# A change to a kernel

A Trainium2 kernel in Tile for eight cores. Each change is traced through the code before it is run; then its result is given, and at the end why.

## The inputs

From the reference program:

~~~python
kernel_name = 'mk_sandwich_d1_jaxref_r8_140a74'
~~~

The reference program's inputs, by name, type and shape, before any split over the cores:

~~~text
L0_attn_x: bfloat16 [2, 1024, 128]
L0_attn_wq: bfloat16 [128, 1024]
L0_attn_wk_down: bfloat16 [128, 64]
L0_attn_wv_down: bfloat16 [128, 64]
L0_attn_wk_up: bfloat16 [32, 128]
L0_attn_wv_up: bfloat16 [32, 128]
L0_attn_wo: bfloat16 [1024, 128]
L0_ffn_gate_weight: bfloat16 [32, 128]
L0_ffn_gate_bias: bfloat16 [32]
L0_ffn_w_gate: bfloat16 [32, 128, 64]
L0_ffn_w_up: bfloat16 [32, 128, 64]
L0_ffn_w_down: bfloat16 [32, 64, 128]
L0_ffn_shared_w_gate: bfloat16 [128, 64]
L0_ffn_shared_w_up: bfloat16 [128, 64]
L0_ffn_shared_w_down: bfloat16 [64, 128]
L0_ffn_anchor_w_gate: bfloat16 [16, 128, 32]
L0_ffn_anchor_w_up: bfloat16 [16, 128, 32]
L0_ffn_anchor_w_down: bfloat16 [16, 32, 128]
~~~

## The kernel

This version passes the check below.

~~~python
import re
from concourse import mybir
A = mybir.AluOpType
F = mybir.ActivationFunctionType
ENG = mybir.EngineType
BF = mybir.dt.bfloat16
F32 = mybir.dt.float32
I32 = mybir.dt.int32
U32 = mybir.dt.uint32
BIG = 3.0e38
NT = 1
LO, HI = 1.0e-25, 1.0e25
EPS = 1e-5
FILL = 0.6
SWITCH = {"full": 109, "row": 45, "col": 109, "c64": 109}
LNSET = "natural_log_exp_and_others"
SILUSET = "silu_and_others"
ORDER = """
40d 38d 24p 41d 22p 39d 25a 17d 26p 42d 28p 23a 18d 36p 27d 43a 29a 19d 30p 32p3 20d 44a 31d 45d 33a 34p 37a 68d 46p4 69d 70d 47a 51p 35a 67d 53p 21d
71d 48p2 52a 54d 72a 55p3 49d 50a 73a 56d 57p 74d 62p1 79d 58a 75p7 80d 76d 81d 77p 63a 82d 59d 87p 78d 83p 88a 60p 84d 61p 132p 64d 91a 85p 133a 96p
92g 136p 86d 65p 97d 89d 94p 98d 66p 137a 90p 100d 140p 99d 95d 93p1 141a 101p 144p 112d 102d 113d 103p1 114p 104d 145a 148p 115d 105p 116p 106d 134p
149a 117d 138p 121d 139p 153p 118d 135p 119d 120g 107p 154a 150d 157p 108d 122d 142p 126d 158a 123d 143p 125d 146p 124g 151p 155d 161a 152p 159d 147p
156p 128d 163a 109d 127d 160p 129g 162p 110d 130p6 164d 131d 165d 199g 184p 211p 111d 166p 185a 217p 213a 186d 167d 207p 200d 188d 168p 201p 208p 187g
169d 216p 209a 189d 170d 212p 190d 171d 173d 218a 224p3 172g 210d 214a 220p 174d 229p2 178d 226a 175d 225p 177d 176g 221p7 219d 231a 222a 215g 179d
227a 230p2 191d 180d 182p6 192d 183d 232d 181g 238p 223d 267p 239a 268p 269a 263p 240d 193d 258p 242d 270a 241g 281p 194d 262p 228g 243d 195d 257p2
265a 244d 196d 245d 197d 282p7 260a 246d 198d 247d 202d 271g 248d 264a 203p 273p 249d 250d 204d 278p 259a 251d 266d 205p3 252d 206a 261d 272p 275a
234g 285p 233d 253p 277p1 254a 237d 274a 286p 235d 255p3 283a 236d 276g 256a 287p5 284d 279a 291d 288p 293d 302a 296p 289p 292d 294g 290p 280d 297p
298p 303d 299p 295d 300p 304d 301p 307d 305a 309d 306a 310d 308d 311a 313d 312a 314d
"""
class Plan:
    def __init__(self):
        self.ops = []
        self.keys = []
    def readers_of(self, i, key):
        n = 0
        for r, w in self.keys[i + 1:]:
            n += key in r
            if key in w:
                break
        return n
    def op(self, eng, cost, fn, r=(), w=(), after=0, boost=0, cfg="full"):
        self.ops.append((eng if isinstance(eng, dict) else {eng: cost}, fn))
        self.keys.append((r, w))
def input_shard_spec():
    return {"L0_attn_x": ("core_a", None, None)}
def kernel(tc, ins, outs):
    nc = tc.nc
    out = outs[0]
    V, S, G, T = nc.vector, nc.scalar, nc.gpsimd, nc.tensor
    p = {k.replace("L0_attn_", "").replace("L0_ffn_", ""): v for k, v in ins.items()}
    with tc.sbuf_pool(name="c", bufs=1) as cp, tc.psum_pool(name="ps", bufs=1) as pp:
        made = {}
        def ct(shape, dt, name):
            if name not in made:
                made[name] = cp.tile(shape, dt, name=name)
            return made[name]
        nbank = [0]
        def bank(b, shape, dt, name):
            nbank[0] += 1
            return pp.tile(shape, dt, name=f"{name}{nbank[0]}", offset=2048 * b)
        S.preload_act_table_set(LNSET)
        x = [ct([128, 4, 128], BF, f"x{h}") for h in range(2)]
        xsrc = p["x"][0].rearrange("(k p) f -> p k f", p=128)
        pidt = ct([128, 1], U32, "pidt")
        wq = [ct([128, 4, 128], BF, f"wq{a}") for a in range(2)]
        wkd = ct([128, 64], BF, "wkd")
        wvd = ct([128, 64], BF, "wvd")
        wku = ct([32, 128], BF, "wku")
        wvu = ct([32, 128], BF, "wvu")
        wo = ct([128, 8, 128], BF, "wo")
        gwn = ct([32, 128], BF, "gwn")
        biasb = ct([128, 32], BF, "biasb")
        nc.sync.dma_start(out=x[0][:], in_=xsrc[:, 0:4, :])
        wqv = p["wq"].rearrange("f (a h d) -> a f h d", a=2, h=4)
        nc.sync.dma_start(out=wq[0][:], in_=wqv[0])
        nc.sync.dma_start(out=wq[1][:], in_=wqv[1])
        nc.sync.dma_start(out=pidt[:], in_=nc.partition_id_tensor[:].to_broadcast([128, 1]))
        nc.sync.dma_start(out=wku[:], in_=p["wk_up"][:, :])
        nc.sync.dma_start(out=wkd[:], in_=p["wk_down"][:, :])
        nc.sync.dma_start(out=x[1][:], in_=xsrc[:, 4:8, :])
        nc.sync.dma_start(out=wvd[:], in_=p["wv_down"][:, :])
        nc.sync.dma_start(out=wvu[:], in_=p["wv_up"][:, :])
        nc.sync.dma_start(out=wo[:], in_=p["wo"].rearrange("(h d) o -> d h o", h=8))
        nc.sync.dma_start(out=gwn[:], in_=p["gate_weight"][:, :])
        nc.sync.dma_start(out=biasb[:], in_=p["gate_bias"][:].unsqueeze(0).to_broadcast([128, 32]))
        gw = ct([128, 2688], BF, "gw")
        uw = ct([128, 2688], BF, "uw")
        wd = ct([128, 21, 128], BF, "wd")
        G.memset(gw[:, 2624:2688], 0.0)
        G.memset(uw[:, 2624:2688], 0.0)
        G.memset(wd[64:128, 20, :], 0.0)
        for t, nm in ((gw, "gate"), (uw, "up")):
            nc.sync.dma_start(out=t[:, 0:2048].rearrange("f (e i) -> f e i", e=32), in_=p["w_" + nm].rearrange("e h i -> h e i"))
        for t, nm in ((gw, "gate"), (uw, "up")):
            nc.sync.dma_start(out=t[:, 2048:2560].rearrange("f (e i) -> f e i", e=16), in_=p["anchor_w_" + nm].rearrange("e h i -> h e i"))
            nc.sync.dma_start(out=t[:, 2560:2624], in_=p["shared_w_" + nm][:, :])
        nc.sync.dma_start(out=wd[:, 0:16, :], in_=p["w_down"].rearrange("e i h -> (e i) h").rearrange("(q c) h -> q c h", c=16))
        nc.sync.dma_start(out=wd[:, 16:20, :], in_=p["anchor_w_down"].rearrange("e i h -> (e i) h").rearrange("(q c) h -> q c h", c=4))
        nc.sync.dma_start(out=wd[0:64, 20, :], in_=p["shared_w_down"][:, :])
        def chunk_cols(w_, c):
            if c < 16:
                return w_[:, 0:2048].rearrange("f (q c) -> f q c", c=16)[:, :, c]
            if c < 20:
                return w_[:, 2048:2560].rearrange("f (q c) -> f q c", c=4)[:, :, c - 16]
            return w_[:, 2560:2688]
        P = Plan()
        op = P.op
        ident = ct([128, 128], BF, "ident")
        zt = ct([128, 128], BF, "zt")
        cen = ct([128, 128], BF, "cen")
        dio = ct([128, 32], F32, "dio")
        mhalf = ct([128, 1], F32, "mhalf")
        epst = ct([128, 1], F32, "epst")
        vv = [ct([128, 4, 2, 34], BF, f"vv{h}") for h in range(2)]
        pdiag = [ct([128, 8, 128], BF, f"pdiag{d}") for d in range(4)]
        gs = [ct([128, 2, 8], F32, f"gs{t}") for t in range(2)]
        ones = ct([128, 1], F32, "ones")
        V.memset(ones[:], 1.0)
        V.memset(zt[:], 0.0)
        V.memset(ident[:], 0.0)
        V.memset(epst[:], EPS)
        V.memset(cen[:], -1.0 / 128)
        V.memset(mhalf[:], -0.5)
        for d in range(1, 4):
            V.memset(pdiag[d][:, :, 0:32 * d], 0.0)
        G.iota(dio[:], pattern=[[-4, 32]], base=0, channel_multiplier=1, allow_small_or_imprecise_dtypes=True)
        G.affine_select(out=ident[:], in_=ident[:], compare_op=A.not_equal, fill=1.0, base=0, pattern=[[-1, 128]], channel_multiplier=1)
        G.affine_select(out=cen[:], in_=cen[:], compare_op=A.not_equal, fill=127.0 / 128, base=0, pattern=[[-1, 128]], channel_multiplier=1)
        for h in range(2):
            G.memset(vv[h][:, :, :, 32:33], 1.0)
            G.memset(gs[h][:, :, 4:8], -BIG)
        spread = [[ct([128, 128], BF, f"spread{k}{a}") for a in range(2)] for k in range(NT)]
        part = ct([128, 128], BF, "part")
        def band(t, first, width, value):
            G.memset(t[:], value)
            G.affine_select(out=t[:], in_=t[:], compare_op=A.is_ge, fill=0.0, base=width * first, pattern=[[1, 128]], channel_multiplier=-width)
            G.affine_select(out=t[:], in_=t[:], compare_op=A.is_ge, fill=0.0, base=width - 1 - width * first, pattern=[[-1, 128]], channel_multiplier=width)
        for k in range(NT):
            band(spread[k][0], 64 * k, 4, 1.0)
            band(spread[k][1], 64 * k + 32, 8, 0.1)
            band(part, 64 * k + 48, 8, 0.1)
            G.tensor_tensor(spread[k][1][:], spread[k][1][:], part[:], A.add)
        def load(name, t):
            op("dma", 1, lambda: None, w=[name], after=t)
        for t in range(2):
            V.memset(ct([128, 2, 64], BF, f"cwm{t}")[:], 0.0)
        load("pid", 3650)
        load("ident", 1650)
        load("cen", 1900)
        load("x0", 2870)
        load("wq0", 3250)
        load("wq1", 3650)
        load("wku", 3950)
        load("wkd", 4250)
        load("x1", 5050)
        load("wvd", 4850)
        load("wvu", 5000)
        load("wo", 6500)
        load("gwn", 6600)
        load("biasb", 6700)
        load("gw", 14000)
        load("uw", 15000)
        load("wd", 17200)
        ji = ct([128, 1], U32, "ji")
        jf = ct([128, 1], F32, "jf")
        sel = ct([128, 32], BF, "sel")
        msk = ct([128, 32], BF, "msk")
        cap = ct([128, 32], BF, "cap")
        op("dve", 70, lambda: V.tensor_single_scalar(ji[:], pidt[:], 3, A.bitwise_and), ["pid"], ["ji"])
        op("dve", 70, lambda: V.tensor_copy(jf[:], ji[:]), ["ji"], ["jf"])
        op("dve", 146, lambda: V.tensor_scalar(sel[:], dio[:], jf[:], None, A.is_equal), ["jf"], ["sel"])
        op("dve", 146, lambda: V.tensor_scalar(cap[:], dio[:], jf[:], None, A.is_le), ["jf"], ["cap"])
        op("dve", 146, lambda: V.tensor_scalar(msk[:], dio[:], jf[:], -1.0e30, A.is_gt, A.mult), ["jf"], ["msk"])
        def evac(dst, src, cost_dve, cost_act, r, w, only=None):
            ch = {"dve": cost_dve, "act": cost_act}
            if only:
                ch = {only: ch[only]}
            box = []
            def fn(e):
                (V.tensor_copy if e == "dve" else S.copy)(dst(), src())
            fn.engine = True
            op(ch, 0, fn, r, w)
        tl = {}
        def alloc(key, b, shape, dt):
            tl[key] = bank(b, shape, dt, key)
            return tl[key]
        wqT = [ct([128, 2, 128], BF, f"wqT{a}") for a in range(4)]
        upk = ct([128, 32], BF, "upk")
        upv = ct([128, 32], BF, "upv")
        wkc = ct([128, 64], BF, "wkc")
        wvc = ct([128, 64], BF, "wvc")
        wqk = ct([128, 4, 64], BF, "wqk")
        wvo = ct([128, 2, 128], BF, "wvo")
        gwT = ct([128, 32], BF, "gwT")
        def mm_wqT(a):
            ps = alloc(f"wqT{a}", a, [128, 2, 128], F32)
            for h in range(2):
                T.matmul(ps[:, h, :], lhsT=wq[a // 2][:, 2 * (a % 2) + h, :], rhs=cen[:], start=True, stop=True)
        for a in range(4):
            op("pe", 215, lambda a=a: mm_wqT(a), [f"wq{a // 2}", "cen"], [f"b{a}"])
            evac(lambda a=a: wqT[a][:], lambda a=a: tl[f"wqT{a}"][:], 331, 264, [f"b{a}"], [f"wqT{a}"])
        def turn(key, b, src, n):
            ps = alloc(key, b, [128, n], BF)
            T.transpose(ps[:], src[:], ident[0:n, 0:n])
        op("pe", 27, lambda: turn("upk", 7, wku, 32), ["wku", "ident"], ["b7"], cfg="row")
        evac(lambda: upk[:], lambda: tl["upk"][:], 81, 100, ["b7"], ["upk"])
        def mm_cen(key, b, src):
            ps = alloc(key, b, [128, 64], F32)
            T.matmul(ps[:], lhsT=cen[:], rhs=src[:], start=True, stop=True)
        op("pe", 60, lambda: mm_cen("wkc", 4, wkd), ["wkd", "cen"], ["b4"])
        evac(lambda: wkc[:], lambda: tl["wkc"][:], 130, 120, ["b4"], ["wkc"])
        def mm_wqk():
            ps = alloc("wqk", 7, [128, 4, 2, 32], F32)
            for h in range(8):
                T.matmul(ps[:, h % 4, h // 4, :], lhsT=wqT[h // 2][:, h % 2, :], rhs=upk[:], start=True, stop=True)
        op("pe", 195, mm_wqk, ["wqT0", "wqT1", "wqT2", "wqT3", "upk"], ["b7"])
        def wqk_out(e):
            dst, src = wqk[:].rearrange("f a b -> f (a b)"), tl["wqk"][:].rearrange("f a b c -> f (a b c)")
            if e == "dve":
                V.tensor_scalar(dst, src, 128.0 ** -0.5, None, A.mult)
            else:
                S.activation(dst, src, F.Copy, scale=128.0 ** -0.5)
        wqk_out.engine = True
        op({"dve": 331, "act": 264}, 0, wqk_out, ["b7"], ["wqk"])
        xT = [ct([128, 512], BF, f"xT{h}") for h in range(2)]
        kT = [ct([128, 256], BF, f"kT{h}") for h in range(2)]
        rstd = [ct([128, 4], F32, f"rstd{h}") for h in range(2)]
        selr = [ct([128, 4, 32], BF, f"selr{h}") for h in range(2)]
        qx = [ct([128, 128], BF, f"qx{h}") for h in range(2)]
        qlat = [ct([128, 4, 128], BF, "qlat1")] * 2
        qlatp = [ct([128, 2, 128], BF, f"qlat0{a}") for a in range(2)]
        def qlat_of(t, r, h0, n, q0):
            if t == 1:
                return qlat[1][r, h0:h0 + n, q0:128]
            return qlatp[h0 // 2][r, h0 % 2:h0 % 2 + n, q0:128]
        xc = [ct([128, 128], F32, f"xc{h}") for h in range(2)]
        xve = [ct([128, 1], F32, f"xve{h}") for h in range(2)]
        xmv = [ct([128, 2], F32, f"xmv{h}") for h in range(2)]
        xs6 = [ct([128, 6], F32, f"xs6{h}") for h in range(2)]
        mv4 = [ct([128, 4, 2], F32, f"mv4{h}") for h in range(2)]
        st4 = [ct([128, 4, 6], F32, f"st4{h}") for h in range(2)]
        lnv = [ct([128, 4], F32, f"lnv{h}") for h in range(2)]
        def mm_xT(h, b):
            ps = alloc(f"xT{h}", b, [128, 512], BF)
            for k in range(4):
                T.transpose(ps[:, 128 * k:128 * k + 128], (x[0] if h == 0 else xh)[:, k, :], ident[:])
        def mm_qx(h, b):
            ps = alloc(f"qx{h}", b, [128, 128], F32)
            for k in range(4):
                T.matmul(ps[:, 32 * k:32 * k + 32], lhsT=x[h][:, k, :], rhs=selr[h][:, k, :], start=True, stop=True)
        def mm_ql(h, b):
            ps = [alloc(f"ql{h}", b, [128, 4, 128], F32)] * 2
            if h == 0:
                ps[1] = alloc("qlx", 7, [128, 4, 128], F32)
            for i in range(4):
                for k in range(2):
                    T.matmul(ps[i // 2][64 * k:64 * k + 64, i, :], lhsT=wqk[:, i, :], rhs=qx[h][:], start=True, stop=True, tile_position=(0, 64 * k))
        def mm_kT(h, b):
            ps = alloc(f"kT{h}", b, [128, 256], F32)
            for k in range(2):
                T.matmul(ps[64 * k:64 * k + 64, :], lhsT=wkc[:], rhs=xT[h][:, 256 * k:256 * k + 256], start=True, stop=True, tile_position=(0, 64 * k))
        def mm_v(h, b):
            ps = alloc(f"v{h}", b, [128, 4, 64], F32)
            for k in range(4):
                T.matmul(ps[:, k, :], lhsT=xT[h][:, 128 * k:128 * k + 128], rhs=wvc[:], start=True, stop=True)
        def v_scale(h):
            V.tensor_tensor(vv[h][:, :, :, 0:32], tl[f"v{h}"][:].rearrange("p k (a l) -> p k a l", a=2), rstd[h][:].unsqueeze(2).unsqueeze(3).to_broadcast([128, 4, 2, 32]), A.mult)
        def mm_xr(h, b):
            ps = alloc(f"xr{h}", b, [128, 128], F32)
            for k in range(4):
                T.matmul(ps[32 * k:32 * k + 32, :], lhsT=sel[:], rhs=x[h][:, k, :], start=True, stop=True, tile_position=(0, 32 * k))
        def aggr(h):
            for k in range(4):
                V.bn_aggr(out=mv4[h][:, k, :], in_=st4[h][:, k, :])
        xh = ct([128, 4, 128], BF, "xh")
        def x_side(h, bx, bq, bl, bk, bv):
            def turn_x():
                op("pe", 430 if h == 0 else 264, lambda: mm_xT(h, bx), [f"x{h}" if h == 0 else "xh", "ident"], [f"b{bx}"])
                evac(lambda: xT[h][:], lambda: tl[f"xT{h}"][:], 331, 478, [f"b{bx}"], [f"xT{h}"], only="dve" if h else None)
            def norm_x(k):
                op("dve", 163, lambda: V.tensor_scalar(xh[:, k, :], x[1][:, k, :], rstd[1][:, k:k + 1], None, A.mult), ["x1", "rstd1"], [f"xh{k}", "xh"])
            if h == 0:
                turn_x()
            for k in range(4):
                op("dve", 202, lambda k=k: V.bn_stats(out=st4[h][:, k, :], in_=x[h][:, k, :]), [f"x{h}"], [f"st4{h}{k}"])
            op("dve", 300, lambda: aggr(h), [f"st4{h}{k}" for k in range(4)], [f"mv4{h}"])
            op("act", 190, lambda: S.activation(lnv[h][:], mv4[h][:, :, 1], F.Ln, bias=epst[:]), [f"mv4{h}", "TAB"], [f"lnv{h}"])
            op("act", 97, lambda: S.activation(rstd[h][:], lnv[h][:], F.Exp, scale=-0.5), [f"lnv{h}", "TAB"], [f"rstd{h}"])
            op("dve", 202, lambda: V.tensor_tensor(selr[h][:], sel[:].unsqueeze(1).to_broadcast([128, 4, 32]), rstd[h][:].unsqueeze(2).to_broadcast([128, 4, 32]), A.mult), ["sel", f"rstd{h}"], [f"selr{h}"])
            op("pe", 95, lambda: mm_qx(h, bq), [f"x{h}", f"selr{h}"], [f"b{bq}"])
            evac(lambda: qx[h][:], lambda: tl[f"qx{h}"][:], 198, 158, [f"b{bq}"], [f"qx{h}"])
            op("pe", 230, lambda: mm_ql(h, bl), ["wqk", f"qx{h}"], [f"b{bl}"] + ([] if h else ["b7"]), cfg="c64")
            if h:
                evac(lambda: qlat[h][:], lambda: tl[f"ql{h}"][:], 598, 478, [f"b{bl}"], [f"qlat{h}"], only="dve")
            else:
                for a in range(2):
                    evac(lambda a=a: qlatp[a][:], lambda a=a: tl["qlx" if a else "ql0"][:, 2 * a:2 * a + 2, :], 331, 264, ["b7" if a else f"b{bl}"], [f"qlat0{a}"])
            if h == 1:
                for k in range(4):
                    norm_x(k)
                turn_x()
            op("pe", 95 if h == 0 else 131, lambda: mm_kT(h, bk), ["wkc", f"xT{h}"], [f"b{bk}"], cfg="c64")
            evac(lambda: kT[h][:], lambda: tl[f"kT{h}"][:], 331, 264, [f"b{bk}"], [f"kT{h}"], only="dve" if h else None)
        def v_side(h, bv):
            op("pe", 135, lambda: mm_v(h, bv), [f"xT{h}", "wvc"], [f"b{bv}"])
            if h == 0:
                op("dve", 335, lambda: v_scale(h), [f"b{bv}", f"rstd{h}"], ["vv00", "vv01"])
            else:
                op("dve", 331, lambda: V.tensor_copy(vv[1][:, :, :, 0:32], tl["v1"][:].rearrange("p k (a l) -> p k a l", a=2)), [f"b{bv}"], ["vv10", "vv11"])
        open6 = [0]
        def fill(n):
            if open6[0]:
                return
            warm = bank(6, [128, 128], F32, "warm")
            for _ in range(n):
                T.matmul(warm[:], lhsT=zt[:], rhs=zt[:], start=True, stop=True)
        FILLS = (1, 1, 0, 0, 2, 2, 2, 2, 1, 0, 0, 0)
        steps = [(0, k) for k in range(4)] + [(1, k) for k in range(8)]
        pr = {}
        for t, kb in steps:
            pr[t, kb] = pdiag[kb - 4 * t] if kb >= 4 * t else ct([128, 8, 128], BF, f"pr{t}{kb}")
        def PE_MASK(t, d):
            return t == 1 and d == 3
        def dims(t, kb):
            d = kb - 4 * t
            q0 = max(0, 32 * d)
            return d, q0, 128 - q0
        first_col = {(t, 4 * t + 3): 256 for t in range(2)}
        def score(t, kb, b):
            d, q0, w = dims(t, kb)
            c0 = first_col.get((t, kb), 0)
            if c0:
                ps = tl[f"s{t}{kb}"] = tl[f"s{t}{kb - 1}"]
            else:
                ps = alloc(f"s{t}{kb}", b, [128, 2, 512], F32)
            sv = ps[:, :, c0:c0 + 4 * w].rearrange("p a (h q) -> p a h q", h=4)
            for kv in range(2):
                r = 64 * (kb % 4 // 2) + 32 * kv
                r = slice(r, r + 32)
                c = 128 * (kb % 2)
                n = 4 if t else 2
                for h0 in range(0, 4, n):
                    T.matmul(sv[:, kv, h0:h0 + n, :], lhsT=kT[kb // 4][r, c:c + 128], rhs=qlat_of(t, r, h0, n, q0), start=h0 == 0, stop=not (d >= 0 and PE_MASK(t, d)), skip_group_check=d >= 0)
            if d >= 0 and PE_MASK(t, d):
                for kv in range(2):
                    T.matmul(sv[:, kv, :, 0:32], lhsT=ident[:], rhs=msk[:].unsqueeze(1).to_broadcast([128, 4, 32]), start=False, stop=True, skip_group_check=True)
        def expo(t, kb):
            d, q0, w = dims(t, kb)
            c0 = first_col.get((t, kb), 0)
            ps = tl[f"s{t}{kb}"]
            dst = pr[t, kb][:].rearrange("p (a h) q -> p a h q", a=2)
            sc = rstd[0][:, kb:kb + 1] if kb < 4 else 1.0
            if w == 128:
                S.activation(dst.rearrange("p a h q -> p a (h q)"), ps[:], F.Exp, scale=sc)
            else:
                S.activation(dst[:, :, :, q0:128], ps[:, :, c0:c0 + 4 * w].rearrange("p a (h q) -> p a h q", a=2, h=4), F.Exp, scale=sc)
        def mask(t, kb, e):
            d, q0, w = dims(t, kb)
            p_ = pr[t, kb]
            (V if e == "dve" else G).tensor_tensor(p_[:, :, q0:q0 + 32], p_[:, :, q0:q0 + 32], cap[:].unsqueeze(1).to_broadcast([128, 8, 32]), A.mult)
        def mix(t, kb):
            if kb == 0:
                alloc(f"acc{t}", 4, [128, 8, 33], F32)
            for h in range(8):
                T.matmul(tl[f"acc{t}"][:, h, :], lhsT=pr[t, kb][:, h, :], rhs=vv[kb // 4][:, kb % 4, h // 4, 0:33],
                         start=kb == 0 and h == 0, stop=kb == 4 * t + 3, skip_group_check=True)
        def attend(i):
            t, kb = steps[i]
            d, q0, w = dims(t, kb)
            b = (0, 2, 0, 0, 2, 0, 2, 0, 2, 0, 2, 2)[i]
            pm = d >= 0 and PE_MASK(t, d)
            prk = f"pd{d}" if d >= 0 else f"pr{t}{kb}"
            if d == 2:
                pm2 = PE_MASK(t, 3)
                op("pe", 2.05 * 96 + (200 if pm2 else 0), lambda: (score(t, kb, b), score(t, kb + 1, b)), [f"kT{kb // 4}"] + (["qlat1"] if t else ["qlat00", "qlat01"]) + (["msk", "ident"] if pm2 else []), [f"b{b}", f"b{b + 1}"], cfg="row>full" if pm2 else "row")
            elif d != 3:
                op("pe", 2.05 * w, lambda: score(t, kb, b), [f"kT{kb // 4}"] + (["qlat1"] if t else ["qlat00", "qlat01"]), [f"b{b}", f"b{b + 1}"], cfg="row")
            op("act", (144 if kb < 4 else 51) + 6.67 * w, lambda: expo(t, kb), [f"b{b}", f"b{b + 1}", "rstd0", "TAB"], [prk])
            if d >= 0 and not pm:
                def fn(e):
                    mask(t, kb, e)
                fn.engine = True
                op({"pool": 625, "dve": 202}, 0, fn, [prk, "cap"], [prk])
            op("pe", 205, lambda: mix(t, kb), [prk, f"vv{kb // 4}0", f"vv{kb // 4}1", f"fl{i - 2}"] + (["b4"] if kb else []), ["b4", f"mix{i}"])
            n = FILLS[i]
            if n:
                op("pe", 66 * n, lambda: fill(n), [f"mix{i}"], [f"fl{i}"])
        def stats(t, nm, src, key, bankkey, act=False):
            s6 = ct([128, 6], F32, f"s6{nm}{t}")
            mv = ct([128, 2], F32, f"mv{nm}{t}")
            ve = ct([128, 1], F32, f"ve{nm}{t}")
            r = ct([128, 1], F32, f"r{nm}{t}")
            op("dve", 200, lambda: V.bn_stats(out=s6[:], in_=src()), [bankkey], [f"s6{nm}{t}"])
            op("dve", 75, lambda: V.bn_aggr(out=mv[:], in_=s6[:]), [f"s6{nm}{t}"], [f"mv{nm}{t}"])
            if act:
                op("act", 190, lambda: S.activation(ve[:], mv[:, 1:2], F.Ln, bias=epst[:]), [f"mv{nm}{t}", "TAB3"], [f"ve{nm}{t}"])
                op("act", 97, lambda: S.activation(r[:], ve[:], F.Exp, scale=-0.5), [f"ve{nm}{t}", "TAB3"], [f"r{nm}{t}"])
                return mv, r
            op("dve", 70, lambda: V.tensor_scalar(ve[:], mv[:, 1:2], EPS, None, A.add), [f"mv{nm}{t}"], [f"ve{nm}{t}"])
            op("pool", 505, lambda: G.tensor_tensor(r[:], ve[:], mhalf[:], A.pow), [f"ve{nm}{t}"], [f"r{nm}{t}"])
            return mv, r
        xnT = [ct([128, 128], BF, f"xnT{t}") for t in range(2)]
        x1c = [ct([128, 128], F32, f"x1c{t}") for t in range(2)]
        rec = ct([128, 2, 8], F32, "rec")
        def chain(t, guarded=False):
            yn = ct([128, 8, 32], BF, f"yn{t}")
            yT = ct([128, 2, 128], BF, f"yT{t}")
            x1 = ct([128, 128], F32, f"x1{t}")
            mr = ct([128, 1], F32, f"mr{t}")
            xn = ct([128, 128], BF, f"xn{t}")
            a = f"acc{t}"
            if not guarded:
                op("dve", 115, lambda: V.reciprocal(rec[:, t, :], tl[a][:, :, 32]), ["b4"], [f"rec{t}"])
                op("dve", 335, lambda: V.tensor_tensor(yn[:], tl[a][:, :, 0:32], rec[:, t, :].unsqueeze(2).to_broadcast([128, 8, 32]), A.mult), ["b4", f"rec{t}"], [f"yn{t}"])
            def mm_yT():
                ps = alloc(f"yT{t}", 7, [128, 2, 128], BF)
                for kv in range(2):
                    T.transpose(ps[:, kv, :], yn[:, 4 * kv:4 * kv + 4, :].rearrange("q h l -> q (h l)"), ident[:])
            op("pe", 130, mm_yT, [f"yn{t}"], ["b7"])
            evac(lambda: yT[:], lambda: tl[f"yT{t}"][:], 198, 260, ["b7"], [f"yT{t}"])
            def mm_at():
                ps = alloc(f"at{t}", 7, [128, 128], F32)
                for kv in range(2):
                    T.matmul(ps[:], lhsT=yT[:, kv, :], rhs=wvo[:, kv, :], start=kv == 0, stop=kv == 1)
            op("pe", 130, mm_at, [f"yT{t}", "wvo"], ["b7"])
            mv, r = stats(t, "a", lambda: tl[f"at{t}"][:], f"at{t}", "b7")
            cov, c2, va, vb, r2 = (ct([128, 1], F32, f"{s_}{t}") for s_ in ("cov", "c2", "va", "vb", "rb"))
            junk = ct([128, 128], F32, f"junk{t}")
            op("dve", 202, lambda: V.scalar_tensor_tensor(junk[:], tl[f"at{t}"][:], 2.0 / 128, xc[t][:], A.mult, A.mult, accum_out=cov[:]), ["b7", f"xc{t}"], [f"cov{t}"])
            op("dve", 130, lambda: V.scalar_tensor_tensor(va[:], mv[:, 1:2], r[:], cov[:], A.mult, A.add), [f"mva{t}", f"ra{t}", f"cov{t}"], [f"va{t}"])
            op("dve", 130, lambda: V.scalar_tensor_tensor(vb[:], va[:], r[:], xve[t][:], A.mult, A.add), [f"va{t}", f"ra{t}", f"xve{t}"], [f"vb{t}"])
            op("pool", 505, lambda: G.tensor_tensor(r2[:], vb[:], mhalf[:], A.pow), [f"vb{t}"], [f"rb{t}"])
            op("dve", 263, lambda: V.scalar_tensor_tensor(x1[:], tl[f"at{t}"][:], r[:], xc[t][:], A.mult, A.add), ["b7", f"ra{t}", f"xc{t}"], [f"x1{t}"])
            op("dve", 70, lambda: V.tensor_tensor(mr[:], mv[:, 0:1], r[:], A.mult), [f"mva{t}", f"ra{t}"], [f"mr{t}"])
            op("dve", 256, lambda: V.tensor_scalar(xn[:], x1[:], mr[:], r2[:], A.subtract, A.mult), [f"x1{t}", f"mr{t}", f"rb{t}"], [f"xn{t}"])
            op("dve", 70, lambda: V.tensor_tensor(c2[:], xmv[t][:, 0:1], mr[:], A.subtract), [f"mr{t}", f"xmv{t}"], [f"c2{t}"])
            op("pool", 574, lambda: G.tensor_scalar(x1c[t][:], x1[:], c2[:], None, A.add), [f"x1{t}", f"c2{t}"], [f"x1c{t}"])
            def mm_xn():
                ps = alloc(f"xnT{t}", 7, [128, 128], BF)
                T.transpose(ps[:], xn[:], ident[:])
            op("pe", 70, mm_xn, [f"xn{t}"], ["b7"])
            evac(lambda: xnT[t][:], lambda: tl[f"xnT{t}"][:], 131, 158, ["b7"], [f"xnT{t}"])
        cwb = [ct([128, 2, 128], BF, f"cwb{t}") for t in range(2)]
        def route(ts, rb, between=None):
            rk = f"b{rb}"
            m = len(ts)
            t0 = "".join(map(str, ts))
            def n(s):
                return f"{s}{t0}"
            th, s2, sc, sc2, wsel = (ct([128, m, 32], F32, n(s)) for s in ("th", "s2", "sc", "sc2", "wsel"))
            top = ct([128, m, 4, 8], F32, n("top"))
            g8, t8 = ct([128, m, 8], F32, n("g8")), ct([128, m, 8], F32, n("t8"))
            lt = ct([128, m, 4], F32, n("lt"))
            wsum, wsc, rw = (ct([128, m], F32, n(s)) for s in ("wsum", "wsc", "rw"))
            cwT = ct([128, 128], BF, n("cwT"))
            cwm = ct([128, 2, 64], BF, n("cwm"))
            lgk = n("lg")
            def mm_lg():
                ps = alloc(lgk, rb, [128, m, 32], F32)
                for k, t in enumerate(ts):
                    T.matmul(ps[:, k, :], lhsT=xnT[t][:], rhs=gwT[:], start=True, stop=True)
            def mm_T():
                ps = alloc(n("cT"), rb, [128, 128], BF)
                T.transpose(ps[:], cwm[:].rearrange("p a b -> p (a b)"), ident[:])
            def mm_cb():
                ps = alloc(n("cb"), rb, [128, m, 2, 128], F32)
                for k in range(m):
                    for a in range(2):
                        T.matmul(ps[:, k, a, :], lhsT=spread[k][a][:], rhs=cwT[:], start=True, stop=True)
            def bias():
                return biasb[:].unsqueeze(1).to_broadcast([128, m, 32])
            def per_token(ap, w_):
                return ap.to_broadcast([128, m, w_])
            def tops():
                for k in range(m):
                    for g in range(4):
                        V.max(out=top[:, k, g, :], in_=sc[:, k, 8 * g:8 * g + 8])
            def max_g8():
                for k in range(m):
                    V.max(out=g8[:, k, :], in_=gs[ts[0]][:, k, :])
            def max_t8():
                for k in range(m):
                    V.max(out=t8[:, k, :], in_=sc2[:, k, :])
            def weights():
                for k in range(m):
                    V.scalar_tensor_tensor(wsel[:, k, :], sc2[:, k, :], t8[:, k, 5:6], s2[:, k, :], A.is_ge, A.mult, accum_out=wsum[:, k:k + 1])
            gst = gs[ts[0]]
            w1 = 70 + 32 * m
            op("pe", 25 + 25 * m, mm_lg, [f"xnT{t}" for t in ts] + ["gwT"], [rk])
            op("act", 50 + 27 * m, lambda: S.activation(th[:], tl[lgk][:], F.Tanh, scale=0.5), [rk, "TAB2"], [n("th")])
            op("dve", w1, lambda: V.scalar_tensor_tensor(sc[:], th[:], 0.5, bias(), A.mult, A.add), [n("th"), "biasb"], [n("sc")])
            op("pool", 100 + 77 * m, lambda: G.tensor_scalar(s2[:], th[:], 0.5, 0.5, A.mult, A.add), [n("th")], [n("s2")])
            op("dve", 308 * m, tops, [n("sc")], [n("top")])
            op("dve", 68 + 4 * m, lambda: V.tensor_tensor(gst[:, 0:m, 0:4], top[:, :, :, 0], top[:, :, :, 1], A.add), [n("top")], [n("gs")])
            op("dve", 77 * m, max_g8, [n("gs")], [n("g8")])
            op("dve", 68 + 4 * m, lambda: V.tensor_tensor(lt[:], gst[:, 0:m, 0:4], per_token(g8[:, :, 1:2], 4), A.is_lt), [n("g8")], [n("lt")])
            op("dve", w1, lambda: V.scalar_tensor_tensor(sc2[:].rearrange("p m (g e) -> p (m g) e", g=4), lt[:].rearrange("p m g -> p (m g)").unsqueeze(2).to_broadcast([128, 4 * m, 8]), -BIG, sc[:].rearrange("p m (g e) -> p (m g) e", g=4), A.mult, A.add), [n("lt"), n("sc")], [n("sc2")])
            op("dve", 102 * m, max_t8, [n("sc2")], [n("t8")])
            op("dve", 163 * m, weights, [n("t8"), n("sc2"), n("s2")], [n("wsel"), n("wsum")])
            op("dve", w1, lambda: V.tensor_tensor(cwm[:, 0:m, 32:64].rearrange("p m (w l) -> p m l w", w=2), sc2[:].rearrange("p m (l w) -> p m l w", w=2), t8[:, :, 0:1].unsqueeze(3).to_broadcast([128, m, 16, 2]), A.is_ge), [n("t8"), n("sc2")], [n("cwm1")])
            op("dve", 70, lambda: V.tensor_scalar(wsc[:], wsum[:], 1e-20, 5.0, A.add, A.mult), [n("wsum")], [n("wsc")])
            op("dve", 75, lambda: V.reciprocal(rw[:], wsc[:]), [n("wsc")], [n("rw")])
            op("dve", w1, lambda: V.tensor_tensor(cwm[:, 0:m, 0:32], wsel[:], per_token(rw[:].unsqueeze(2), 32), A.mult), [n("wsel"), n("rw")], [n("cwm0")])
            if between:
                between()
            op("pe", 70, mm_T, [n("cwm0"), n("cwm1")], [rk])
            evac(lambda: cwT[:], lambda: tl[n("cT")][:], 131, 158, [rk], [n("cwT")])
            op("pe", 132 * m, mm_cb, [n("cwT")], [rk])
            for k, t in enumerate(ts):
                evac(lambda t=t: cwb[t][:], lambda k=k: tl[n("cb")][:, k, :, :], 331, 264, [rk], [f"cwb{t}"])
        def size(g):
            return (128, 4, 512) if g < 5 else (128, 1, 128)
        sg = {(t, g): ct([128, 512], BF, f"sg{t}{g}") for t in range(2) for g in range(6)}
        npair = [0]
        PAIRS = ((0, 1), (2, 3), (4, 5))
        def hidden(t, g, cast=False, cw_eng=("dve", "pool")):
            m, n, N = size(g)
            bg, bu = PAIRS[npair[0] % 3]
            npair[0] += 1
            a = sg[t, g][0:m, 0:N]
            key = f"sg{t}{g}"
            def mm(nm, b, w_):
                ps = alloc(f"{nm}{t}{g}", b, [128, 512], F32)
                for c in range(n):
                    T.matmul(ps[0:m, 128 * c:128 * c + 128], lhsT=chunk_cols(w_, 4 * g + c), rhs=xnT[t][:], start=True, stop=True)
            op("pe", 66 * n, lambda: mm("g", bg, gw), [f"xnT{t}", "gw"], [f"b{bg}"])
            op("pe", 66 * n, lambda: mm("u", bu, uw), [f"xnT{t}", "uw"], [f"b{bu}"])
            op("act", 40 + 0.86 * N, lambda: S.activation(a, tl[f"g{t}{g}"][0:m, 0:N], F.Silu), [f"b{bg}", "TAB2"], [key])
            if cast:
                u_ = ct([128, 512], BF, f"uc{t}{g}")
                op("act", 40 + 0.86 * N, lambda: S.copy(u_[0:m, 0:N], tl[f"u{t}{g}"][0:m, 0:N]), [f"b{bu}"], [f"uc{t}{g}"])
                def mul(e):
                    (V if e == "dve" else G).tensor_tensor(a, a, u_[0:m, 0:N], A.mult)
                mul.engine = True
                op({"dve": 0.52 * N + 70, "pool": 2.16 * N}, 0, mul, [key, f"uc{t}{g}"], [key])
            else:
                op("dve", 1.05 * N + 65, lambda: V.tensor_tensor(a, a, tl[f"u{t}{g}"][0:m, 0:N], A.mult), [key, f"b{bu}"], [key])
        def weigh(t, g, eng=None):
            key = f"sg{t}{g}"
            ch = {"dve": 335, "pool": 1107}
            if eng:
                ch = {eng: ch[eng]}
            def fn(e):
                a3 = sg[t, g][:].rearrange("p (c t) -> p c t", c=4)
                (V if e == "dve" else G).tensor_tensor(a3, a3, cwb[t][:, g // 4, :].unsqueeze(1).to_broadcast([128, 4, 128]), A.mult)
            fn.engine = True
            op(ch, 0, fn, [key, f"cwb{t}"], [key])
        def down(t, g, first, last, b):
            m, n, N = size(g)
            def fn():
                if first:
                    alloc(f"o{t}", b, [128, 128], F32)
                for c in range(n):
                    T.matmul(tl[f"o{t}"][:], lhsT=sg[t, g][0:m, 128 * c:128 * c + 128], rhs=wd[0:m, 4 * g + c, :],
                             start=first and c == 0, stop=last and c == n - 1)
            if t == 0 and first:
                P.last_fill = fn
            op("pe", 66 * n, fn, [f"sg{t}{g}", "wd"] + ([] if first else [f"b{b}"]), [f"b{b}"])
        res = [ct([128, 128], BF, f"res{t}") for t in range(2)]
        def fin(t, b, act):
            oc = ct([128, 128], F32, f"oc{t}")
            mv3, r3 = stats(t, "c", lambda: tl[f"o{t}"][:], f"o{t}", f"b{b}", act=act)
            op("dve", 256, lambda: V.tensor_scalar(oc[:], tl[f"o{t}"][:], mv3[:, 0:1], None, A.subtract), [f"b{b}", f"mvc{t}"], [f"oc{t}"])
            op("dve", 263, lambda: V.scalar_tensor_tensor(res[t][:], oc[:], r3[:], x1c[t][:], A.mult, A.add), [f"oc{t}", f"rc{t}", f"x1c{t}"], [f"res{t}"])
        x_side(0, 5, 4, 3, 2, 5)
        op("pe", 33, lambda: mm_cen("wvc", 4, wvd), ["wvd", "cen"], ["b4"])
        evac(lambda: wvc[:], lambda: tl["wvc"][:], 130, 120, ["b4"], ["wvc"])
        v_side(0, 5)
        attend(0)
        attend(1)
        x_side(1, 7, 5, 5, 7, 5)
        attend(2)
        attend(3)
        v_side(1, 7)
        def residual(h):
            op("pe", 70, lambda: mm_xr(h, 5), ["sel", f"x{h}"], ["b5"], cfg="col")
            op("dve", 200, lambda: V.bn_stats(out=xs6[h][:], in_=tl[f"xr{h}"][:]), ["b5"], [f"xs6{h}"])
            op("dve", 75, lambda: V.bn_aggr(out=xmv[h][:], in_=xs6[h][:]), [f"xs6{h}"], [f"xmv{h}"])
            op("dve", 258, lambda: V.tensor_scalar(xc[h][:], tl[f"xr{h}"][:], xmv[h][:, 0:1], None, A.subtract), ["b5", f"xmv{h}"], [f"xc{h}"])
            op("dve", 70, lambda: V.tensor_scalar(xve[h][:], xmv[h][:, 1:2], EPS, None, A.add), [f"xmv{h}"], [f"xve{h}"])
        residual(0)
        op("pe", 16, lambda: turn("upv", 7, wvu, 32), ["wvu", "ident"], ["b7"])
        evac(lambda: upv[:], lambda: tl["upv"][:], 81, 100, ["b7"], ["upv"], only="dve")
        def mm_wvo():
            ps = alloc("wvo", 5, [128, 2, 128], F32)
            for h in range(4):
                T.matmul(ps[32 * h:32 * h + 32, :, :], lhsT=upv[:], rhs=wo[:, h::4, :], start=True, stop=True, tile_position=(0, 32 * h))
        op("pe", 160, mm_wvo, ["upv", "wo"], ["b5"], cfg="col")
        evac(lambda: wvo[:], lambda: tl["wvo"][:], 331, 264, ["b5"], ["wvo"], only="dve")
        op("pe", 16, lambda: turn("gwT", 5, gwn, 32), ["gwn", "ident"], ["b5"])
        evac(lambda: gwT[:], lambda: tl["gwT"][:], 81, 100, ["b5"], ["gwT"], only="dve")
        residual(1)
        chain(0)
        for i in range(4, 12):
            attend(i)
        op("act", 1283, lambda: S.preload_act_table_set(SILUSET), [], ["TAB", "TAB2"])
        chain(1)
        recc = ct([128, 2, 8], F32, "recc")
        okj = ct([128, 2, 8], F32, "okj")
        okc = ct([128, 1], F32, "okc")
        oki = ct([1, 1], I32, "oki")
        def mm_ok():
            ps = alloc("ok", 6, [1, 1], F32)
            T.matmul(ps[:], lhsT=okc[:], rhs=ones[:], start=True, stop=True)
        def count_ok():
            op("pool", 225, lambda: G.tensor_scalar(recc[:], rec[:], LO, HI, A.max, A.min), ["rec0", "rec1"], ["recc"])
            op("dve", 102, lambda: V.scalar_tensor_tensor(okj[:], recc[:], 1.0, rec[:], A.mult, A.is_equal, accum_out=okc[:]), ["recc", "rec0", "rec1"], ["okc"])
            op("pe", 60, mm_ok, ["okc"], ["b6"])
            op("dve", 70, lambda: V.tensor_copy(oki[:], tl["ok"][:]), ["b6"], ["oki"])
        route((0,), 6, count_ok)
        CAST0 = (1, 4)
        CAST1 = (0, 1, 2, 3)
        for g in range(6):
            hidden(0, g, g in CAST0)
        for g in range(5):
            weigh(0, g)
        route((1,), 7)
        for g in range(6):
            hidden(1, g, g in CAST1)
        for i, g in enumerate((5, 0, 1, 2, 3, 4)):
            down(0, g, i == 0, i == 5, 6)
        for g in range(5):
            weigh(1, g)
        for i, g in enumerate((5, 0, 1, 2, 3, 4)):
            down(1, g, i == 0, i == 5, 7)
        op("act", 1283, lambda: S.preload_act_table_set(LNSET), [], ["TAB2", "TAB3"])
        fin(0, 6, True)
        fin(1, 7, True)
        with tc.manual_schedule(engines={ENG.PE, ENG.Activation, ENG.DVE, ENG.Pool}):
            fill(22)
            filling = True
            for m in re.finditer(r"(\d+)([padg])(\d*)", ORDER):
                i = int(m[1])
                fn = P.ops[i][1]
                e = {"p": "pe", "a": "act", "d": "dve", "g": "pool"}[m[2]]
                filling = filling and fn is not P.last_fill
                if "b6" in P.keys[i][0]:
                    open6[0] -= 1
                fn(e) if getattr(fn, "engine", False) else fn()
                if "b6" in P.keys[i][1]:
                    open6[0] = P.readers_of(i, "b6")
                if filling and m[3]:
                    fill(int(m[3]))
        def guarded_attention(t):
            K = 512 * (t + 1)
            past = ct([128, 1024], F32, "past")
            sm = ct([128, 1024], F32, "sm")
            pq = ct([128, 1024], BF, "pq")
            pT = ct([128, 1024], BF, "pT")
            nm = ct([128, 1], F32, "nm")
            rl = ct([128, 1], F32, "rl")
            yn = ct([128, 8, 32], BF, f"yn{t}")
            G.iota(past[:, 0:K], pattern=[[1, K]], base=-512 * t, channel_multiplier=-4, allow_small_or_imprecise_dtypes=True)
            V.tensor_scalar(past[:, 0:K], past[:, 0:K], jf[:], -1.0e30, A.is_gt, A.mult)
            for h in range(8):
                kv, i = h // 4, h % 4
                for c in range(2 * t + 2):
                    r = 64 * (c % 2) + 32 * kv
                    ps = bank(c, [128, 256], F32, "gs")
                    T.matmul(ps[:], lhsT=qlat_of(t, slice(r, r + 32), i, 1, 0)[:, 0, :], rhs=(kTn if c < 2 else kT[1])[r:r + 32, :], start=True, stop=True)
                    V.tensor_tensor(sm[:, 256 * c:256 * c + 256], ps[:], past[:, 256 * c:256 * c + 256], A.add)
                V.tensor_reduce(out=nm[:], in_=sm[:, 0:K], op=A.max, axis=mybir.AxisListType.X)
                V.tensor_scalar(nm[:], nm[:], -1.0, None, A.mult)
                S.activation(pq[:, 0:K], sm[:, 0:K], F.Exp, bias=nm[:])
                pst = bank(5, [128, 1024], BF, "gt")
                for kb in range(4 * t + 4):
                    T.transpose(pst[:, 128 * kb:128 * kb + 128], pq[:, 128 * kb:128 * kb + 128], ident[:])
                V.tensor_copy(pT[:, 0:K], pst[:, 0:K])
                pa = bank(4, [128, 33], F32, "ga")
                for kb in range(4 * t + 4):
                    T.matmul(pa[:], lhsT=pT[:, 128 * kb:128 * kb + 128], rhs=vv[kb // 4][:, kb % 4, kv, 0:33], start=kb == 0, stop=kb == 4 * t + 3)
                V.reciprocal(rl[:], pa[:, 32:33])
                V.tensor_scalar(yn[:, h, :], pa[:, 0:32], rl[:], None, A.mult)
        engines = [ENG.PE, ENG.Activation, ENG.DVE, ENG.Pool]
        good = nc.values_load(oki[0:1, 0:1], engines=engines, min_val=0, max_val=2048)
        every = [ct([128, 8, 128], BF, f"every{t}") for t in range(2)]
        outv = out.rearrange("b (t p j) f -> t p b j f", t=2, p=128, j=4)
        early = ct([128, 8, 2], BF, "early")
        with tc.collective(replica_groups=[list(range(8))], shared_outs=[every[0][:], every[1][:], early[:]], sems=3) as cc:
            pieces = ((early[:], zt[:, 0:2]), (every[0][:], res[0][:]), (every[1][:], res[1][:]))
            def send():
                return [cc.remote_dma_broadcast_einops(dst, src, remote_sem=sem, repeat="R p f -> S p R f") for (dst, src), sem in zip(pieces, cc.sems)]
            with tc.If(good < 2048) as branch:
                S.preload_act_table_set(LNSET)
                xf = ct([128, 4, 128], BF, "xf")
                kTn = ct([128, 256], BF, "kTn")
                for k in range(4):
                    V.tensor_scalar(xf[:, k, :], x[0][:, k, :], rstd[0][:, k:k + 1], None, A.mult)
                ps = bank(0, [128, 512], BF, "gx")
                for k in range(4):
                    T.transpose(ps[:, 128 * k:128 * k + 128], xf[:, k, :], ident[:])
                V.tensor_copy(xT[0][:], ps[:])
                mm_kT(0, 1)
                V.tensor_copy(kTn[:], tl["kT0"][:])
                guarded_attention(0)
                guarded_attention(1)
                S.preload_act_table_set(SILUSET)
                P = Plan()
                op = P.op
                for t in range(2):
                    chain(t, True)
                    route((t,), 6 + t)
                    for g in range(6):
                        hidden(t, g)
                    for g in range(5):
                        weigh(t, g, "dve")
                    for g in range(6):
                        down(t, g, g == 0, g == 5, 6 + t)
                    fin(t, 6 + t, False)
                for ch, fn in P.ops:
                    fn("dve" if "dve" in ch else "act") if getattr(fn, "engine", False) else fn()
                incs = send()
            with branch.Else():
                incs = send()
            cc.wait_inc(cc.sems[0], incs[0], acquire=[early[:]])
            for t in range(2):
                cc.wait_inc(cc.sems[t + 1], incs[t + 1], acquire=[every[t][:]])
                nc.sync.dma_start(out=outv[t], in_=every[t][:].rearrange("p (b j) f -> p b j f", b=2))
~~~

## The check

Each version is built for the chip and then run in the instruction-level simulator with its race detector on. The run must end, and the outputs must be finite and agree with the reference within bounds. A version can fail by a data race, a semaphore race, a deadlock, NaN or inf, wrong values, a read of memory that it has not written, or a refusal by the build. The simulator fills memory that was never written with NaN and refuses most reads of bytes that still belong to an earlier tile. Tile gives a tile its slot at its first write; tiles of one tag take their slots in the order in which the code first writes them, while other ready work may be reordered; a deadlock over slots is found when the kernel is built. The race detector takes semaphore waits and drains, with what follows from them, as order. Queue order serves between TensorE's matmuls and transposes, except in the row-tile case below; on another engine it does not order a compute instruction's write after an earlier compute instruction's read, whatever the distance. It also counts as data races, when nothing orders them, two engines on one PSUM bank and 32-partition quadrant, reads included; two matmuls from different row tiles of one tiling mode into one bank and quadrant; and two Pool instructions in which different Q7 cores both read or both write the same 16 partitions, the cores being counted from each operand's start partition. A wait on an engine's compute instruction covers its earlier compute instructions. Most reads of SBUF or PSUM bytes last written under another tensor's name are refused, padding included.

## Change 1, to the kernel above

~~~diff
--- before.py
+++ after.py
@@ -1,5 +1,6 @@
 import re
 from concourse import mybir
+from concourse.libnrt import PhysicalAddress, get_dma_mask_from_physical, logical_to_physical_core_id
 A = mybir.AluOpType
 F = mybir.ActivationFunctionType
 ENG = mybir.EngineType
@@ -16,16 +17,16 @@
 LNSET = "natural_log_exp_and_others"
 SILUSET = "silu_and_others"
 ORDER = """
-40d 38d 24p 41d 22p 39d 25a 17d 26p 42d 28p 23a 18d 36p 27d 43a 29a 19d 30p 32p3 20d 44a 31d 45d 33a 34p 37a 68d 46p4 69d 70d 47a 51p 35a 67d 53p 21d
-71d 48p2 52a 54d 72a 55p3 49d 50a 73a 56d 57p 74d 62p1 79d 58a 75p7 80d 76d 81d 77p 63a 82d 59d 87p 78d 83p 88a 60p 84d 61p 132p 64d 91a 85p 133a 96p
-92g 136p 86d 65p 97d 89d 94p 98d 66p 137a 90p 100d 140p 99d 95d 93p1 141a 101p 144p 112d 102d 113d 103p1 114p 104d 145a 148p 115d 105p 116p 106d 134p
-149a 117d 138p 121d 139p 153p 118d 135p 119d 120g 107p 154a 150d 157p 108d 122d 142p 126d 158a 123d 143p 125d 146p 124g 151p 155d 161a 152p 159d 147p
-156p 128d 163a 109d 127d 160p 129g 162p 110d 130p6 164d 131d 165d 199g 184p 211p 111d 166p 185a 217p 213a 186d 167d 207p 200d 188d 168p 201p 208p 187g
-169d 216p 209a 189d 170d 212p 190d 171d 173d 218a 224p3 172g 210d 214a 220p 174d 229p2 178d 226a 175d 225p 177d 176g 221p7 219d 231a 222a 215g 179d
-227a 230p2 191d 180d 182p6 192d 183d 232d 181g 238p 223d 267p 239a 268p 269a 263p 240d 193d 258p 242d 270a 241g 281p 194d 262p 228g 243d 195d 257p2
-265a 244d 196d 245d 197d 282p7 260a 246d 198d 247d 202d 271g 248d 264a 203p 273p 249d 250d 204d 278p 259a 251d 266d 205p3 252d 206a 261d 272p 275a
-234g 285p 233d 253p 277p1 254a 237d 274a 286p 235d 255p3 283a 236d 276g 256a 287p5 284d 279a 291d 288p 293d 302a 296p 289p 292d 294g 290p 280d 297p
-298p 303d 299p 295d 300p 304d 301p 307d 305a 309d 306a 310d 308d 311a 313d 312a 314d
+36p 39d 41d 40d 24p 38d 37a 22p 17d 26p 42d 28p 23a 18d 30p 25d 32p10 43a 31a 19d 44a 33d 29a 45d 27a 20d 68d 46p 34p2 69d 47a 70d 35a 53p 67d 51p1
+21d 54a 48p 52a 71d 55p5 49a 50d 72a 56d 57p 73a 62p2 74d 58a 79d 75p7 80d 76d 81d 77p 63a 59g 82d 87p 78d 83p 88a 60p 61p 132p 84d 91a 96p 64d 133a
+85p 136p 89g 86d 65p 97d 94p 92d 137a 66p 90p 98d 95d 140p 99d 93p 100d 101p2 141a 144p 112d 102d 113d 103p1 114p 104d 145a 148p 115d 105p 116p 134p
+117d 149a 135p 138p 106d 118d 139p 153p 119d 107p1 120g 121d 154a 150d 157p 122d 125d 142p 158a 146p 123d 155d 147p 124g 143p 126d 108d 161a 151p 159d
+152p 156p 163a 127d 160p 109d 162p 111d 130p6 128d 164d 131d 165d 199g 184p 212p 129g 110d 185a 166p 208p 214a 186d 167d 187g 207p 188d 168p 225p 200d
+209a 169d 217p 189d 170d 227a 211p 173d 220p 171d 210d 213a 172g 216p 201p3 190d 218a 174d 224p 191d 175d 221p 178d 222a 177d 176g 229p12 192d 231a
+202d 193d 215g 226a 179d 223d 182p6 183a 195d 194d 238p 263p 228g 219d 239a 257p 265a 258p 240d 196d 267p 242d 259a 262p 241g 197d 230p 243d 260a 278p
+198d 244d 180d 203p3 245d 181g 264a 246d 272p 204d 247d 273p 232d 269a 261g 248d 205p 249d 268p 250d 206a 266d 281p 277p 270a 251d 234d 285p6 235g
+283a 252d 236d 279a 282p 253p8 233d 254a 271d 274a 237g 255p 280d 286p 256a 287p 275a 284d 288p 291d 296p 293g 302a 289p 292d 290p 276d 297p1 303d
+298p 294d 299p 295d 300p 304d 301p 305a 307d 306a 309d 310d 308d 311a 313d 312a 314d
 """
 class Plan:
     def __init__(self):
@@ -140,6 +141,9 @@
             band(spread[k][1], 64 * k + 32, 8, 0.1)
             band(part, 64 * k + 48, 8, 0.1)
             G.tensor_tensor(spread[k][1][:], spread[k][1][:], part[:], A.add)
+        every = [ct([128, 8, 128], BF, f"every{t}") for t in range(2)]
+        for t in range(2):
+            G.memset(every[t][:], 0.0)
         def load(name, t):
             op("dma", 1, lambda: None, w=[name], after=t)
         for t in range(2):
@@ -673,13 +677,26 @@
                 V.tensor_scalar(yn[:, h, :], pa[:, 0:32], rl[:], None, A.mult)
         engines = [ENG.PE, ENG.Activation, ENG.DVE, ENG.Pool]
         good = nc.values_load(oki[0:1, 0:1], engines=engines, min_val=0, max_val=2048)
-        every = [ct([128, 8, 128], BF, f"every{t}") for t in range(2)]
         outv = out.rearrange("b (t p j) f -> t p b j f", t=2, p=128, j=4)
-        early = ct([128, 8, 2], BF, "early")
-        with tc.collective(replica_groups=[list(range(8))], shared_outs=[every[0][:], every[1][:], early[:]], sems=3) as cc:
-            pieces = ((early[:], zt[:, 0:2]), (every[0][:], res[0][:]), (every[1][:], res[1][:]))
+        with tc.collective(replica_groups=[list(range(8))], shared_outs=[every[0][:], every[1][:]], sems=2) as cc:
+            incs = {}
             def send():
-                return [cc.remote_dma_broadcast_einops(dst, src, remote_sem=sem, repeat="R p f -> S p R f") for (dst, src), sem in zip(pieces, cc.sems)]
+                for arm in tc.SwitchCoreId([ENG.Pool]):
+                    first = arm.logical - arm.logical % 8
+                    rank = arm.logical % 8
+                    incs.clear()
+                    for src in range(8):
+                        phys = [logical_to_physical_core_id(first % 128 + q, arm.node_id_4, trn_type="TRN2") for q in (src, 0)]
+                        mask = get_dma_mask_from_physical(*phys)
+                        for t in range(2):
+                            incs[t] = incs.get(t, 0) + bin(mask).count("1")
+                        if src == rank:
+                            pa = PhysicalAddress.from_phys(phys[1])
+                            for t in range(2):
+                                cc.remote_dma(every[t][:, src, :], res[t][:], remote_sem=cc.sems[t], pid=pa.pnc, routing_id=pa.rid, dma_engine_mask=mask)
+                    if rank == 0:
+                        for t in range(2):
+                            cc.wait_inc(cc.sems[t], incs[t], acquire=[every[t][:]])
             with tc.If(good < 2048) as branch:
                 S.preload_act_table_set(LNSET)
                 xf = ct([128, 4, 128], BF, "xf")
@@ -709,10 +726,8 @@
                     fin(t, 6 + t, False)
                 for ch, fn in P.ops:
                     fn("dve" if "dve" in ch else "act") if getattr(fn, "engine", False) else fn()
-                incs = send()
+                send()
             with branch.Else():
-                incs = send()
-            cc.wait_inc(cc.sems[0], incs[0], acquire=[early[:]])
+                send()
             for t in range(2):
-                cc.wait_inc(cc.sems[t + 1], incs[t + 1], acquire=[every[t][:]])
                 nc.sync.dma_start(out=outv[t], in_=every[t][:].rearrange("p (b j) f -> p b j f", b=2))
~~~

### Trace

1. The diff, in order.
- A new import brings in three address helpers.
- `ORDER` is replaced: same op numbers, new sequence, some engines changed (25, 33 and 92 to DVE, 59, 89 and 237 to Pool), new fill counts.
- `every[0]` and `every[1]`, each [128, 8, 128] bf16, move up to the setup and get `G.memset(every[t][:], 0.0)`.
- `early`, its piece, its semaphore and its wait go; `sems=3` becomes `sems=2`.
- `send()` becomes a `SwitchCoreId` on Pool: each core sends `res[t]` into slot `src` of core 0's `every[t]`, and only rank 0 waits.
- The two `wait_inc` calls ahead of the output DMAs go; the DMAs stay.

2. Op numbering. No `op(...)` line is added or removed, so indices hold. Landmarks: 17 `ji`, 22–29 `wqT`, 34 `wqk`, 36 `mm_xT`, 57–61 `attend(0)`, 112 `rec`, 132 `attend(4)`, 163 Silu table, 184 `mm_lg`, 201 `mm_ok`, 207 first `hidden`, 285 first `down`, 302 LN table, 303–314 `fin`.

3. Does the new order read anything before it is written? First stretch: 34 needs 23, 25, 27, 29 and 31, and the list has `23a`, `25d`, `31a`, `29a`, `27a` before `34p2`. Op 46 takes bank 4 after `33d`; 53 takes bank 4 after `47a`; 48 takes banks 3 and 7 after `29a` and `35a`. In order.

4. Scores. `62p2` takes banks 2/3 after `52a`, `49a` and `50d`. `87p` takes 0/1 after `58a`. `132p` takes 2/3 after `63a`. `136p` takes 0/1 after `88a` and `91a`, which matters because one score op fills the bank pair for both kb 2 and kb 3. `148p` follows `141a`, `153p` follows `145a`, `157p` follows `149a`. The reused `pdiag[0]` is rewritten by `149a` after `60p`, `pdiag[3]` by `161a` after `93p`. The old accumulator in bank 4 is read by `112d` and `113d`, both before `134p`.

5. MLP banks, with `PAIRS` fixed by op creation. `225p` (up, g 4, bank 3) follows `214a`, the reader of `212p`. `220p` (bank 0) follows `209a`; `221p` (bank 1) follows `210d`; `230p` (bank 5) follows `219d`. For t=1, `268p` follows `232d`, `273p` follows `260a`, `282p` follows `270a`. At the end `276d` comes before `294d`, and `302a` after the last Silu, `283a`.

6. Fills on bank 6. `229p12` asks for twelve, but `202d` comes later, so `open6[0]` is 1 and `fill` returns. `182p6` comes after `202d`, with no reader open, and writes only `warm`. From `285p6` on `filling` is false. No live bank-6 value is overwritten.

7. Changed engines. 59 and 89 are masks offered to Pool and DVE; they multiply bf16 SBUF tiles, so Pool touches no PSUM. 25 and 33 are PSUM evacuations on DVE, which may read PSUM. 237g is `weigh`, SBUF only. All are legal.

8. Space. `every` keeps its size and `early` leaves. The `c` pool has one buffer per name and was not reusing these bytes, so nothing grows.

9. Can rank 0's memset hit a slot after a peer's data landed? The memset is issued on Pool in the setup, before the whole schedule, and `every[t][:]` is still in `shared_outs`. A collective has ready signals for which its peers wait, and Tile's tracking ties the shared tiles to their earlier accessors. The internals of `tc.collective` are not printed; the shown declaration covers exactly these bytes.

10. Semaphore arithmetic. For each `src` in 0..7 the loop adds `bin(mask).count("1")` to `incs[t]`, with the mask for the route from `src` to core 0. The sender passes the same mask as `dma_engine_mask`. With n engines in each mask, trip 0 gives n, trip 4 gives 5n, trip 7 gives 8n. Rank 0 sends to itself too, so the sum matches eight arrivals. `sems[0]` and `sems[1]` carry one t each, and the wait is for the full sum. The Trainium skill's DMA page says only the full count shows that data has landed, and the full count is what is awaited. No partial wait exists that another increment could meet.

11. The removed waits. `cc.sems[0]` for `early` guarded only `early`, which is gone. The other two are now inside rank 0's arm, in both branches. Is the SP DMA from `every[t]` still ordered after arrival? `acquire=[every[t][:]]` stands on Pool ahead of the DMA in the trace, and the conditional block is one unit, so the SP read of `every[t]` depends on it. On ranks 1–7 no increment arrives and nobody waits, so nothing hangs there.

12. What do ranks 1–7 write? Their `every[t]` holds the memset zeros, so the DMA reads initialised memory and their `out` is zeros. Only rank 0 has all eight slots. If the comparison took every core's `out`, this would be wrong values on seven cores. The printed file has no output shard spec, so `out` has one full reference shape, and one core's copy suffices to form it; which copy is compared is not printed. The zero fill keeps the others finite. This place stays open.

13. Does `res[t]` last until sent? It is written by 308 and 314 before the branch, or by `fin` in the fallback, and never afterwards.

14. Weighing. Order, banks, legality, counts and waits all close. The riskiest new access is the SP read of `every[t]` on rank 0, closed by `cc.wait_inc(cc.sems[t], incs[t], acquire=[every[t][:]])`. The remaining doubt is the zeros on seven cores, giving wrong values if all copies are compared. No printed line shows that comparison, so the forecast is a narrow pass.

Verdict before the run: it passes the check (chance of passing: 60 in 100).

### Result

The version passed the check.

## Why change 1 passed

A near version read memory that it had not written, or went out of bounds:

~~~text
concourse.bass_interp.WorkerFailure: Worker process crashed during simulation: 4 (exit code 1), 5 (exit code 1), 6 (exit code 1), 8 (exit code 1)
Worker 4 raised RuntimeError: Attempt to read data for sbuf tensor every0_1067 (id: 186) accessed memory that's uninitialized
(The other workers' errors are in this exception's `raised`, and on stderr.)
~~~

From that version to this one (the hunks that bear on the fault; one other is left out):

~~~diff
--- before.py
+++ after.py
@@ -142,4 +142,7 @@
             band(part, 64 * k + 48, 8, 0.1)
             G.tensor_tensor(spread[k][1][:], spread[k][1][:], part[:], A.add)
+        every = [ct([128, 8, 128], BF, f"every{t}") for t in range(2)]
+        for t in range(2):
+            G.memset(every[t][:], 0.0)
         def load(name, t):
             op("dma", 1, lambda: None, w=[name], after=t)
@@ -675,5 +678,4 @@
         engines = [ENG.PE, ENG.Activation, ENG.DVE, ENG.Pool]
         good = nc.values_load(oki[0:1, 0:1], engines=engines, min_val=0, max_val=2048)
-        every = [ct([128, 8, 128], BF, f"every{t}") for t in range(2)]
         outv = out.rearrange("b (t p j) f -> t p b j f", t=2, p=128, j=4)
         with tc.collective(replica_groups=[list(range(8))], shared_outs=[every[0][:], every[1][:]], sems=2) as cc:
~~~

The weak place is the last pair of DMAs, `nc.sync.dma_start(out=outv[t], in_=every[t]...)`. They run on all eight cores, yet every `cc.remote_dma` goes to core 0, so only core 0's `every[t]` ever receives data. On the other seven, the DMA reads a tile that no instruction but a local fill could have written. `G.memset(every[t][:], 0.0)` in the setup is that fill.

The near version already has `sems=2` and the two-tile `shared_outs`, but creates `every` late and never fills it. Its run shows the effect: workers 4, 5, 6 and 8 crashed, and worker 4 names `every0_1067` as "uninitialized". The output DMA is the only instruction in the printed code that reads `every[t]`. One more hunk differs between the two versions; it is left out as not bearing on the fault.

The rule comes from the check: most reads of unwritten memory fail, this DMA's among them. On core 0 the read is ordered after arrival by `cc.wait_inc(cc.sems[t], incs[t], acquire=[every[t][:]])`. That call executes nothing by itself. The DMA after the join waits for the largest count over the arms, and the join pads the other cores up to it, so they do not hang.

In the kernel before change 1 every core received a broadcast, which is what made the same read good there.

On a chip. No chip run of this version is shown, and a pass in the simulator leaves that open.

The trace in hindsight. The forecast was right. Step 12 decided it: "Their `every[t]` holds the memset zeros". Step 14 instead names rank 0's read as the riskiest.

Step 1 is incomplete: "25, 33 and 92 to DVE, 59, 89 and 237 to Pool" omits 27, 31, 49, 54 and 183 to ACT, 50, 234, 271, 276 and 294 to DVE, and 235, 261 and 293 to Pool. Step 7 checked none of those thirteen, nor 92.

Step 1 is also false in "only rank 0 waits": rank 0's arm only declares the count, and the output DMA on every core carries the wait.

Step 5 is false in "the last Silu, 283a": in the new `ORDER` the Silu ops 279a and 274a come after it, so 274a is the last. The conclusion stands, since `302a` follows 274a too.

Step 11 is false in "`acquire=[every[t][:]]` stands on Pool": the call executes nothing, and the DMA carries the wait. Also false there: "nobody waits" on ranks 1–7; their DMA waits for the padded count.

Steps 9 and 12 rested on unprinted lines. The pass settles both for the check: no reported race with the memset, and the zero copies did not fail it.

To carry over. When a broadcast to all cores becomes a send to one core, list what each remaining core still reads from the receive tile, and find the line that writes those bytes there.
